# A change to a kernel

A Trainium2 kernel in Tile for eight cores. Each change is traced through the code before it is run; then its result is given, and at the end why.

## The inputs

From the reference program:

~~~python
kernel_name = 'mk_xattn_ffn_d2_seqx_r8_4420fe'
~~~

The reference program's inputs, by name, type and shape, before any split over the cores:

~~~text
x: bfloat16 [2, 256, 512]
ctx_4096: bfloat16 [2, 512, 512]
L0_xattn_x1_scale: bfloat16 [1]
L0_xattn_x1_zp: bfloat16 [1]
L0_xattn_x2_scale: bfloat16 [1]
L0_xattn_x2_zp: bfloat16 [1]
L0_ffn_c1_w: bfloat16 [16, 512]
L0_ffn_c2_w: bfloat16 [1792, 16]
L0_ffn_w1: bfloat16 [1792, 512]
L0_ffn_w2t: bfloat16 [1792, 512]
L1_xattn_Wq: bfloat16 [512, 4096]
L1_xattn_bq: bfloat16 [4096]
L1_xattn_Wkv: bfloat16 [512, 2048]
L1_xattn_bkv: bfloat16 [2048]
L1_xattn_Wo: bfloat16 [4096, 512]
L1_xattn_bo: bfloat16 [512]
L1_ffn_route_w: bfloat16 [8, 512]
L1_ffn_A: bfloat16 [8, 16, 512]
L1_ffn_Bw: bfloat16 [8, 512, 16]
~~~

## The kernel

This version passes the check below.

~~~python
import numpy as np
import concourse.bass as bass
from concourse import mybir
from concourse.masks import make_identity
F32 = mybir.dt.float32
F16 = mybir.dt.float16
BF16 = mybir.dt.bfloat16
ALU = mybir.AluOpType
ACTF = mybir.ActivationFunctionType
AX = mybir.AxisListType
MAGIC = 12582912.0
EPS = 1e-5
RSQ = ACTF.Abs_reciprocal_sqrt
GROUPS = [list(range(8))]
def input_shard_spec():
    eight = ("core_a", "core_b", "hbm")
    return {
        "x": ("core_a", ("core_b", "hbm"), None),
        "L1_xattn_Wq": (None, eight),
        "L1_xattn_bq": (eight,),
    }
def kernel(tc, ins, outs):
    nc = tc.nc
    out = outs[0]
    with (
        tc.sbuf_pool(name="w", bufs=1) as wp,
        tc.sbuf_pool(name="a", bufs=1) as ap_,
        tc.sbuf_pool(name="r", bufs=3) as rp,
        tc.psum_pool(name="ps", bufs=1) as pp,
    ):
        with tc.manual_schedule():
            last = body(tc, nc, ins, wp, ap_, rp, pp)
        full = out[:, :, :].rearrange("b s n -> (b s) n").rearrange("(r p) n -> p r n", p=64)
        for i, eng in enumerate((nc.sync, nc.scalar)):
            eng.dma_start(out=full[:, :, i * 256 : (i + 1) * 256], in_=last[i][:])
def body(tc, nc, ins, wp, ap_, rp, pp):
    def mm_bank(shape=(128, 512), dt=F32, name="mm"):
        return pp.tile(list(shape), dt, name=name, tag="mm", bufs=4)
    def pt_bank(shape, dt, name="pt"):
        return pp.tile(list(shape), dt, name=name, tag="pt", bufs=2)
    def o_bank(shape, dt=F32, name="o"):
        return pp.tile(list(shape), dt, name=name, tag="o", bufs=1)
    def sb(shape, dt, name):
        return ap_.tile(list(shape), dt, name=name)
    x = ins["x"]
    ctx = ins["ctx_4096"]
    sc = sb([128, 4], BF16, "sc")
    xn = sb([64, 512], BF16, "xn")
    nc.sync.dma_start(out=xn[:], in_=x[0])
    def load_scalar(eng, i, nme):
        eng.dma_start(
            out=sc[:, i : i + 1],
            in_=ins["L0_xattn_" + nme][:].rearrange("(o f) -> o f", o=1).to_broadcast([128, 1]),
        )
    load_scalar(nc.scalar, 0, "x1_scale")
    load_scalar(nc.scalar, 2, "x2_scale")
    load_scalar(nc.gpsimd, 1, "x1_zp")
    load_scalar(nc.gpsimd, 3, "x2_zp")
    c1d = sb([32, 512], BF16, "c1d")
    nc.vector.memset(c1d[:], 0.0)
    nc.scalar.dma_start(out=c1d[0:16], in_=ins["L0_ffn_c1_w"][:, :])
    wz = sb([128, 512], F16, "wz")
    nc.vector.memset(wz[:], 0.0)
    dum = o_bank([128, 512], F32, "dum")
    def keep_warm(n):
        for _ in range(n):
            nc.tensor.matmul(dum[:], lhsT=wz[:, 0:128], rhs=wz[:], start=True, stop=True)
    TA, TB = (0, 3), (3, 7)
    w2src = ins["L0_ffn_w2t"][:, :].rearrange("(h t p) n -> p h t n", p=128, h=2)
    w2 = {}
    for pc, (t0, t1) in enumerate((TA, TB)):
        for h in range(2):
            w2[pc, h] = wp.tile([128, t1 - t0, 512], BF16, name=f"w2_{pc}{h}")
    def load_w2(pc, h):
        t0, t1 = (TA, TB)[pc]
        nc.sync.dma_start(out=w2[pc, h][:], in_=w2src[:, h, t0:t1, :])
    load_w2(0, 0)
    pid = nc.sync.partition_id()
    bsel = pid // 4
    ctxn = sb([128, 4, 512], BF16, "ctxn")
    ctxT = [wp.tile([128, 4, 512], BF16, name=f"ctxT{i}") for i in range(2)]
    nc.sync.dma_start(out=ctxn[:], in_=ctx[bass.ds(bsel, 1)].rearrange("b (k p) n -> p (b k) n", p=128))
    c2n = sb([128, 14, 16], BF16, "c2n")
    nc.sync.dma_start(out=c2n[:], in_=ins["L0_ffn_c2_w"][:, :].rearrange("(p t) r -> p t r", t=14))
    w1T = wp.tile([128, 4, 1792], BF16, name="w1T")
    nc.sync.dma_start_transpose(out=w1T[:], in_=ins["L0_ffn_w1"][:, :])
    for pc, h in ((1, 0), (1, 1), (0, 1)):
        load_w2(pc, h)
    wk = wp.tile([128, 4, 128], BF16, name="wk")
    wv = wp.tile([128, 4, 128], BF16, name="wv")
    wkv = ins["L1_xattn_Wkv"][:, :].rearrange("(k p) n -> p k n", p=128)
    nc.sync.dma_start(out=wk[:], in_=wkv[:, :, bass.ds(pid * 128, 128)])
    ctxo = sb([128, 4, 512], BF16, "ctxo")
    nc.sync.dma_start(out=ctxo[:], in_=ctx[bass.ds(1 - bsel, 1)].rearrange("b (k p) n -> p (b k) n", p=128))
    nc.sync.dma_start(out=wv[:], in_=wkv[:, :, bass.ds(pid * 128 + 1024, 128)])
    bkv = ins["L1_xattn_bkv"]
    bk = sb([128, 1], BF16, "bk")
    bv = sb([128, 1], BF16, "bv")
    bq = sb([128, 4], BF16, "bq")
    bo = sb([128, 4], BF16, "bo")
    wq = [wp.tile([128, 4, 256], BF16, name=f"wq{i}") for i in range(2)]
    wqsrc = ins["L1_xattn_Wq"][:, :].rearrange("(k p) n -> p k n", p=128)
    with nc.allow_non_contiguous_dma(reason="small bias columns"):
        nc.sync.dma_start(out=bk[:], in_=bkv[bass.ds(pid * 128, 128)].rearrange("(p o) -> p o", o=1))
        nc.sync.dma_start(out=bv[:], in_=bkv[bass.ds(pid * 128 + 1024, 128)].rearrange("(p o) -> p o", o=1))
        nc.sync.dma_start(out=bq[:], in_=ins["L1_xattn_bq"][:].rearrange("(h p) -> p h", p=128))
    nc.sync.dma_start(out=wq[0][:], in_=wqsrc[:, :, 0:256])
    apid = nc.scalar.partition_id()
    absel = apid // 4
    vpid = nc.vector.partition_id()
    vbsel = vpid // 4
    ones16 = sb([128, 128], F16, "ones16")
    nc.vector.memset(ones16[:], 1.0 / 512.0)
    mhalf = sb([64, 1], F32, "mhalf")
    nc.vector.memset(mhalf[:], -0.5)
    epst = sb([128, 1], F32, "epst")
    nc.vector.memset(epst[:], EPS)
    warm = sb([128, 1], F32, "warm")
    nc.scalar.activation(warm[:], epst[:], RSQ)
    id16 = sb([128, 128], F16, "id16")
    make_identity(nc, id16[:])
    idb = sb([128, 128], BF16, "idb")
    make_identity(nc, idb[:])
    st = sb([64, 6], F32, "st")
    nc.vector.bn_stats(st[:], xn[:])
    mv = sb([64, 2], F32, "mv")
    nc.vector.bn_aggr(mv[:], st[:])
    rs1 = sb([64, 1], F32, "rs1")
    nc.vector.tensor_scalar(mv[:, 1:2], mv[:, 1:2], EPS, None, ALU.add)
    nc.gpsimd.tensor_tensor(rs1[:], mv[:, 1:2], mhalf[:], ALU.pow)
    c2d = sb([128, 14, 64], BF16, "c2d")
    nc.gpsimd.memset(c2d[:], 0.0)
    nc.gpsimd.tensor_copy(c2d[:, :, 0:16], c2n[:])
    nc.gpsimd.tensor_copy(c2d[:, :, 32:48], c2n[:])
    scf = sb([128, 2], F32, "scf")
    nc.vector.tensor_copy(scf[:], sc[:, 0:2])
    s1, z1 = scf[:, 0:1], scf[:, 1:2]
    is1 = sb([128, 1], F32, "is1")
    nc.vector.reciprocal(is1[:], s1)
    u1 = sb([64, 512], F32, "u1")
    nc.vector.tensor_scalar(u1[:], xn[:], mv[:, 0:1], rs1[:], ALU.subtract, ALU.mult)
    scf2 = sb([128, 2], F32, "scf2")
    nc.vector.tensor_copy(scf2[:], sc[:, 2:4])
    s2, z2 = scf2[:, 0:1], scf2[:, 1:2]
    is2 = sb([128, 1], F32, "is2")
    nc.vector.reciprocal(is2[:], s2)
    nz2 = sb([128, 128], F16, "nz2")
    nc.vector.tensor_scalar(nz2[:], ones16[:], z2, -512.0, ALU.mult, ALU.mult)
    s12 = sb([128, 1], F32, "s12")
    nc.vector.tensor_mul(s12[:], s1, s2)
    nc.vector.tensor_scalar(u1[:], u1[:], is1[0:64], z1[0:64], ALU.mult, ALU.add)
    nc.vector.tensor_scalar(u1[:], u1[:], MAGIC, MAGIC, ALU.add, ALU.max)
    q1n = sb([64, 512], F16, "q1n")
    nc.vector.tensor_scalar(q1n[:], u1[:], MAGIC + 255.0, MAGIC, ALU.min, ALU.subtract)
    keep_warm(3)
    xps = pt_bank([128, 4, 64], BF16, "xps")
    for k in range(4):
        nc.tensor.transpose(xps[:, k, :], xn[:, k * 128 : (k + 1) * 128], idb[0:64, 0:64])
    xT = sb([128, 4, 64], BF16, "xT")
    nc.scalar.copy(xT[:], xps[:])
    keep_warm(6)
    c1j = sb([32, 512], F32, "c1j")
    c1m = sb([32, 1], F32, "c1m")
    nc.scalar.activation(c1j[:], c1d[:], ACTF.Identity, scale=-1.0 / 512.0, accum_out=c1m[:])
    c1hl = sb([32, 2, 512], F16, "c1hl")
    u2 = [sb([128, 512], F32, f"u2_{k}") for k in range(4)]
    q2 = [sb([128, 512], F16, f"q2_{k}") for k in range(4)]
    nc.scalar.activation(c1j[:], c1d[:], ACTF.Identity, bias=c1m[:])
    nc.gpsimd.tensor_copy(c1hl[:, 0], c1j[:])
    nc.gpsimd.tensor_sub(c1hl[:, 1], c1j[:], c1hl[:, 0])
    for k in range(3):
        nc.scalar.activation(u2[k][:], ctxn[:, k], ACTF.Relu, bias=z2, scale=is2[:])
    nc.vector.tensor_scalar(u2[3][:], ctxn[:, 3], is2[:], z2, ALU.mult, ALU.add)
    q1ps = pt_bank([128, 4, 64], F16, "q1ps")
    for k in range(4):
        nc.tensor.transpose(q1ps[:, k, :], q1n[:, k * 128 : (k + 1) * 128], id16[0:64, 0:64])
    q1T = sb([128, 4, 64], F16, "q1T")
    nc.vector.tensor_scalar(q1T[:], q1ps[:], z1, None, ALU.subtract)
    c2T = sb([64, 1792], BF16, "c2T")
    c2v = c2T[:].rearrange("r (p t) -> r t p", t=14)
    c2ps = []
    for h in range(2):
        ps = mm_bank([64, 7, 128], BF16, "c2ps")
        for t in range(7):
            nc.tensor.transpose(ps[:, t, :], c2d[:, 7 * h + t, :], idb[:])
        c2ps.append(ps)
    def ctx_transposes(kk, src):
        cps = pt_bank([128, 2, 512], BF16, "cps")
        for k in range(2):
            for c in range(4):
                nc.tensor.transpose(
                    cps[:, k, c * 128 : (c + 1) * 128],
                    src[:, c, (2 * kk + k) * 128 : (2 * kk + k + 1) * 128], idb[:],
                )
        return cps
    x1ps = mm_bank([128, 4, 64], F32, "x1ps")
    for n in range(4):
        for k in range(4):
            nc.tensor.matmul(
                x1ps[:, n, :], lhsT=nz2[:], rhs=q1T[:, k, :], start=(n == 0 and k == 0), stop=False,
                skip_group_check=True,
            )
    c1T = sb([128, 2, 4, 64], F16, "c1T")
    nmag = sb([128, 1], F32, "nmag")
    nc.gpsimd.memset(nmag[:], -MAGIC)
    def round_in(k):
        if k == 3:
            nc.vector.tensor_scalar(u2[k][:], u2[k][:], 0.0, 255.0, ALU.max, ALU.min)
        else:
            nc.vector.tensor_scalar(u2[k][:], u2[k][:], 255.0, MAGIC, ALU.min, ALU.add)
    def round_out(k):
        if k == 1:
            nc.scalar.activation(q2[k][:], u2[k][:], ACTF.Identity, bias=nmag[:])
        elif k == 3:
            nc.vector.tensor_scalar(q2[k][:], u2[k][:], MAGIC, MAGIC, ALU.add, ALU.subtract)
        else:
            nc.vector.tensor_scalar(q2[k][:], u2[k][:], MAGIC, None, ALU.subtract)
    round_in(0)
    round_in(3)
    round_in(1)
    round_out(0)
    round_out(1)
    round_in(2)
    round_out(3)
    round_out(2)
    c1ps = mm_bank([128, 2, 4, 32], F16, "c1ps")
    for k in (0, 1, 3, 2):
        if k == 1:
            for j in range(2):
                for kk in range(4):
                    nc.tensor.transpose(c1ps[:, j, kk, :], c1hl[:, j, kk * 128 : (kk + 1) * 128], id16[0:32, 0:32])
        for n in range(4):
            nc.tensor.matmul(
                x1ps[:, n, :], lhsT=q2[k][:, n * 128 : (n + 1) * 128], rhs=q1T[:, k, :],
                start=False, stop=(k == 2), skip_group_check=True,
            )
    cps = [ctx_transposes(0, ctxn)]
    keep_warm(1)
    nc.scalar.copy(
        c1T[:].rearrange("p j k (d s) -> p (j k) d s", d=2),
        c1ps[:].rearrange("p j k s -> p (j k) s").unsqueeze(2).to_broadcast([128, 8, 2, 32]),
    )
    for h in range(2):
        nc.scalar.copy(c2v[:, 7 * h : 7 * h + 7, :], c2ps[h][:])
    nc.scalar.copy(ctxT[0][:, 0:2, :], cps[0][:])
    x1T = sb([128, 4, 64], F32, "x1T")
    nc.vector.scalar_tensor_tensor(x1T[:], x1ps[:], s12[:], xT[:], ALU.mult, ALU.add)
    xall = sb([128, 8, 4, 64], F16, "xall")
    rec = [wp.tile([128, 8, 64], F16, name=f"rec{h}") for h in range(4)]
    oall = [wp.tile([64, 8, 256], BF16, name=f"oall{i}") for i in range(2)]
    shared = [xall[:], *[r[:] for r in rec], *[o[:] for o in oall]]
    x1h = sb([128, 4, 64], F16, "x1h")
    nc.vector.tensor_copy(x1h[:], x1T[:])
    x1l = sb([128, 4, 64], F16, "x1l")
    nc.vector.tensor_sub(x1l[:], x1T[:], x1h[:])
    rps = o_bank([64, 64], F32, "rps")
    mps = pp.tile([128, 64], F32, name="mps", tag="acc", bufs=1)
    for j, xx, first, last in ((0, x1h, True, False), (1, x1h, False, False), (None, x1h, True, False), (0, x1l, False, True), (None, x1l, False, True)):
        for k in range(4):
            dst, w = (mps, ones16[:]) if j is None else (rps, c1T[:, j, k, :])
            nc.tensor.matmul(dst[:], lhsT=w, rhs=xx[:, k, :], start=(first and k == 0), stop=(last and k == 3))
    cps.append(ctx_transposes(1, ctxn))
    R = sb([64, 64], F16, "R")
    nc.vector.tensor_copy(R[:], rps[:])
    nc.vector.tensor_sub(R[32:64], rps[32:64], R[32:64])
    x1c = sb([128, 4, 64], F16, "x1c")
    nc.vector.tensor_tensor(x1c[:], x1T[:], mps[:].unsqueeze(1).to_broadcast([128, 4, 64]), ALU.subtract)
    sq1 = sb([128, 4, 64], BF16, "sq1")
    nc.scalar.activation(sq1[:], x1c[:], ACTF.Square)
    nc.scalar.copy(ctxT[0][:, 2:4, :], cps[1][:])
    inter = []
    for pc, (t0, t1) in enumerate((TA, TB)):
        it = mm_bank([128, (t1 - t0) * 128], F32, f"inter{pc}")
        for h in range(2):
            nc.tensor.matmul(
                it[h * 64 : (h + 1) * 64, :], lhsT=R[:],
                rhs=c2T[:, h * 896 + t0 * 128 : h * 896 + t1 * 128], start=True, stop=True,
            )
        inter.append(it)
    masks, bmax = [], []
    for pc, it in enumerate(inter):
        nb = it.shape[1] // 32
        bm = sb([128, nb], F32, f"bmax{pc}")
        nc.vector.tensor_reduce(bm[:], it[:].rearrange("p (b s) -> p b s", s=32), AX.X, ALU.max)
        bmax.append(bm)
    for pc, it in enumerate(inter):
        nb = it.shape[1] // 32
        mask = sb([128, nb, 32], F16, f"mask{pc}")
        nc.vector.tensor_tensor(
            mask[:], it[:].rearrange("p (b s) -> p b s", s=32), bmax[pc][:].unsqueeze(2).to_broadcast([128, nb, 32]),
            ALU.is_equal,
        )
        masks.append(mask)
    mTs = {}
    def mask_transposes(pc):
        t0, t1 = (TA, TB)[pc]
        mflat = masks[pc][:].rearrange("p b s -> p (b s)")
        mT = pt_bank([128, t1 - t0, 128], F16, "mT")
        for t in range(t1 - t0):
            nc.tensor.transpose(mT[:, t, :], mflat[:, t * 128 : (t + 1) * 128], id16[:])
        mTs[pc] = mT
    hp = [mm_bank([128, 7, 64], F32, "hps") for h in range(2)]
    def h_tiles(h, t0, t1):
        for t in range(t0, t1):
            for k in range(4):
                c = (7 * h + t) * 128
                nc.tensor.matmul(
                    hp[h][:, t, :], lhsT=w1T[:, k, c : c + 128], rhs=x1c[:, k, :],
                    start=(k == 0), stop=(k == 3),
                )
    h_tiles(0, 0, 4)
    vps = o_bank([128, 64], F32, "vps")
    for k in range(4):
        nc.tensor.matmul(vps[:], lhsT=ones16[:], rhs=sq1[:, k, :], start=(k == 0), stop=(k == 3))
    rs2 = sb([128, 64], F32, "rs2")
    h_tiles(0, 4, 7)
    h_tiles(1, 0, 4)
    mask_transposes(0)
    h_tiles(1, 4, 7)
    mask_transposes(1)
    G, Hs = {}, {}
    for h in range(2):
        Hs[h] = sb([128, 7, 64], F16, f"Hs{h}")
        nc.scalar.activation(Hs[h][:], hp[h][:], ACTF.Relu)
        if h == 0:
            nc.scalar.activation(rs2[:], vps[:], RSQ, bias=epst[:])
        for pc in (h, 1 - h):
            t0, t1 = (TA, TB)[pc]
            g = sb([128, t1 - t0, 64], F16, f"G{pc}{h}")
            nc.vector.tensor_tensor(g[:], mTs[pc][:, :, h * 64 : (h + 1) * 64], Hs[h][:, t0:t1, :], ALU.mult)
            G[pc, h] = g
    fps = mm_bank([128, 4, 64], F32, "fps")
    for i, (pc, h) in enumerate(((0, 0), (1, 0), (1, 1), (0, 1))):
        nt = G[pc, h].shape[1]
        for t in range(nt):
            for n in range(4):
                nc.tensor.matmul(
                    fps[:, n, :], lhsT=w2[pc, h][:, t, n * 128 : (n + 1) * 128], rhs=G[pc, h][:, t, :],
                    start=(i == 0 and t == 0 and n == 0), stop=(i == 3 and t == nt - 1), skip_group_check=True,
                )
    with tc.collective(replica_groups=GROUPS, shared_outs=shared, sems=7) as cc:
        SCALE = 1.0 / float(np.sqrt(128.0))
        KT = wp.tile([128, 2, 512], F16, name="KT")
        V = wp.tile([128, 2, 4, 128], F16, name="V")
        bqs = sb([128, 4], F32, "bqs")
        def k_proj(i, kps=None, k0=0, k1=4):
            kps = kps or mm_bank(name="kps")
            for k in range(k0, k1):
                nc.tensor.matmul(kps[:], lhsT=wk[:, k, :], rhs=ctxT[i][:, k, :], start=(k == 0), stop=(k == 3))
            return kps
        def k_out(kps, bb):
            nc.scalar.activation(
                KT[:, bass.ds(bb, 1), :].rearrange("p b s -> p (b s)"), kps[:], ACTF.Identity, bias=bk[:]
            )
        def v_proj(i, vp=None, s0=0, s1=4):
            vp = vp or mm_bank([128, 4, 128], name="vp")
            for s in range(s0, s1):
                for k in range(4):
                    nc.tensor.matmul(
                        vp[:, s, :], lhsT=ctxT[i][:, k, s * 128 : (s + 1) * 128], rhs=wv[:, k, :],
                        start=(k == 0), stop=(k == 3),
                    )
            return vp
        def v_out(vp, bb):
            nc.vector.tensor_copy(
                V[:, bass.ds(bb, 1), :, :].rearrange("p b s d -> p (b s d)"), vp[:].rearrange("p s d -> p (s d)")
            )
        kps0 = k_proj(0, None, 0, 2)
        x2h = sb([128, 4, 64], F16, "x2h")
        f0 = sb([128, 4, 64], F32, "f0")
        nc.vector.tensor_tensor(f0[:], fps[:], rs2[:].unsqueeze(1).to_broadcast([128, 4, 64]), ALU.mult)
        nc.vector.tensor_add(x2h[:], f0[:], x1T[:])
        x2q = sb([128, 4, 64], BF16, "x2q")
        nc.scalar.activation(x2q[:], x2h[:], ACTF.Square)
        m3 = pp.tile([128, 64], F32, name="m3", tag="acc", bufs=1)[:]
        v3 = o_bank([128, 64], F32, "v3")[:]
        for k in range(4):
            nc.tensor.matmul(m3, lhsT=ones16[:], rhs=x2h[:, k, :], start=(k == 0), stop=(k == 3))
        k_proj(0, kps0, 2, 3)
        for k in range(4):
            nc.tensor.matmul(v3, lhsT=ones16[:], rhs=x2q[:, k, :], start=(k == 0), stop=(k == 3))
        k_proj(0, kps0, 3, 4)
        msq = sb([128, 64], F32, "msq")
        nc.scalar.activation(msq[:], m3, ACTF.Square)
        var3 = sb([128, 64], F32, "var3")
        nc.vector.tensor_sub(var3[:], v3, msq[:])
        x2c = sb([128, 4, 64], F32, "x2c")
        nc.vector.tensor_tensor(x2c[:], x2h[:], m3.unsqueeze(1).to_broadcast([128, 4, 64]), ALU.subtract)
        rs3 = sb([128, 64], F32, "rs3")
        nc.scalar.activation(rs3[:], var3[:], RSQ, bias=epst[:])
        xn3 = sb([128, 4, 64], F16, "xn3")
        nc.vector.tensor_tensor(xn3[:], x2c[:], rs3[:].unsqueeze(1).to_broadcast([128, 4, 64]), ALU.mult)
        inc = cc.remote_dma_broadcast_einops(xall[:], xn3[:], remote_sem=cc.sems[0], repeat="R p k t -> S p R k t")
        cc.wait_inc(cc.sems[0], inc, acquire=[xall[:]])
        cpo = [ctx_transposes(i, ctxo) for i in range(2)]
        nc.scalar.copy(ctxT[1][:, 0:2, :], cpo[0][:])
        nc.vector.tensor_copy(ctxT[1][:, 2:4, :], cpo[1][:])
        x2T = sb([128, 4, 64], F32, "x2T")
        nc.gpsimd.tensor_add(x2T[:], f0[:], x1T[:])
        vp0 = v_proj(0)
        nc.scalar.activation(warm[:], rs3[:, 0:1], ACTF.Exp)
        wosrc = ins["L1_xattn_Wo"][:, :].rearrange("(r g p) n -> g p r n", p=128, g=4)
        wo = [wp.tile([128, 8, 512], BF16, name=f"wo{h}") for h in range(4)]
        an = sb([128, 512], BF16, "an")
        rn = sb([8, 512], BF16, "rn")
        bwn = sb([128, 8, 64], BF16, "bwn")
        nc.gpsimd.memset(wq[1][0:1, 0, 0:1], 0.0)
        nc.sync.dma_start(out=wq[1][:], in_=wqsrc[:, :, 256:512])
        nc.sync.dma_start(out=an[:], in_=ins["L1_ffn_A"][:, :, :].rearrange("e r d -> (e r) d"))
        nc.sync.dma_start(out=rn[:], in_=ins["L1_ffn_route_w"][:, :])
        nc.sync.dma_start(out=wo[0][:], in_=wosrc[0])
        nc.sync.dma_start(out=wo[1][:], in_=wosrc[1])
        nc.sync.dma_start(
            out=bwn[:], in_=ins["L1_ffn_Bw"][:, :, :].rearrange("e (p t) r -> p e (t r)", t=4)
        )
        with nc.allow_non_contiguous_dma(reason="small bias columns"):
            nc.sync.dma_start(out=bo[:], in_=ins["L1_xattn_bo"][:].rearrange("(h p) -> p h", p=128))
        nc.sync.dma_start(out=wo[2][:], in_=wosrc[2])
        nc.sync.dma_start(out=wo[3][:], in_=wosrc[3])
        k_out(kps0, absel)
        nc.vector.tensor_scalar(bqs[:], bq[:], SCALE, None, ALU.mult)
        v_out(vp0, vbsel)
        kps1 = k_proj(1)
        k_out(kps1, 1 - absel)
        means = {}
        accs = []
        mone = sb([128, 1], F32, "mone")
        nc.vector.memset(mone[:], -1.0)
        incs, QT, OT, units, pairs = {}, {}, {}, {}, {}
        def q_proj(h, k0=0, k1=4):
            if h == 0:
                for b in range(2):
                    QT[h, b] = mm_bank([128, 256], name="qps")
                    for k in range(4):
                        nc.tensor.matmul(
                            QT[h, b][:], lhsT=wq[0][:, k, 0:128], rhs=xall[:, 4 * b : 4 * b + 4, k, :],
                            start=(k == 0), stop=(k == 3),
                        )
                return
            if k0 == 0:
                QT[h] = mm_bank([128, 8, 64], name="qps")
            qps = QT[h]
            for k in range(k0, k1):
                nc.tensor.matmul(
                    qps[:], lhsT=wq[h // 2][:, k, (h % 2) * 128 : (h % 2 + 1) * 128], rhs=xall[:, :, k, :],
                    start=(k == 0), stop=(k == 3),
                )
        def q_out(h):
            if h == 0:
                for b in range(2):
                    qb = rp.tile([128, 256], F16, name=f"QTs{b}", bufs=1)
                    if b == 0:
                        nc.vector.tensor_scalar(qb[:], QT[h, b][:], bq[:, h : h + 1], SCALE, ALU.add, ALU.mult)
                    else:
                        nc.scalar.activation(qb[:], QT[h, b][:], ACTF.Identity, bias=bqs[:, h : h + 1], scale=SCALE)
                    QT[h, b] = qb[:]
                return
            q = rp.tile([128, 512], F16, name="QT", bufs=2)
            src = QT[h][:].rearrange("p r t -> p (r t)")
            nc.scalar.activation(q[:], src, ACTF.Identity, bias=bqs[:, h : h + 1], scale=SCALE)
            for b in range(2):
                QT[h, b] = q[:, b * 256 : (b + 1) * 256]
        def where(u):
            return u // 4, (u // 2) % 2, u % 2
        def stage_s(u):
            h, b, qt = where(u)
            sps = mm_bank(name="sps")
            nc.tensor.matmul(sps[:], lhsT=QT[h, b][:, qt * 128 : (qt + 1) * 128], rhs=KT[:, b, :], start=True, stop=True)
            units[u] = sps
        def stage_m(u):
            sps = units[u]
            nm = rp.tile([128, 1], F32, name="nm", bufs=4)
            nc.vector.tensor_reduce(nm[:], sps[:], AX.X, ALU.max, negate=True)
            units[u] = (sps, nm)
        def stage_e(u):
            sps, nm = units[u]
            P = rp.tile([128, 512], F16, name="P", bufs=4)
            sm = rp.tile([128, 1], F32, name="sm", bufs=4)
            nc.scalar.activation(P[:], sps[:], ACTF.Exp, bias=nm[:], accum_out=sm[:])
            units[u] = (P, sm)
        def stage_r(u):
            P, sm = units[u]
            rs = rp.tile([128, 1], F32, name="rs", bufs=4)
            if u in POOL_R:
                nc.gpsimd.tensor_tensor(rs[:], sm[:], mone[:], ALU.pow)
            else:
                nc.vector.reciprocal(rs[:], sm[:])
            units[u] = (P, rs)
        def stage_n(u):
            P, rs = units[u]
            Pn = rp.tile([128, 512], F16, name="Pn", bufs=3)
            if u in POOL_N:
                nc.gpsimd.tensor_tensor(Pn[:], P[:], rs[:].to_broadcast([128, 512]), ALU.mult)
            else:
                nc.vector.tensor_scalar(Pn[:], P[:], rs[:], None, ALU.mult)
            units[u] = Pn
        POOL_N = (7, 9, 11, 13)
        POOL_R = POOL_N
        whole = {}
        def stage_t(u):
            h, b, qt = where(u)
            if qt == 0:
                ptp = pt_bank([128, 4, 256], F16, "ptp")
                pairs[h, b] = [ptp[:, m, :] for m in range(4)]
                whole[h, b] = ptp
            Pn = units[u]
            for m in range(4):
                nc.tensor.transpose(pairs[h, b][m][:, qt * 128 : (qt + 1) * 128], Pn[:, m * 128 : (m + 1) * 128], id16[:])
        def stage_c(h, b):
            pts = rp.tile([128, 4, 256], F16, name="pts", bufs=2)
            eng = nc.scalar.copy if b == 1 and h < 2 else nc.vector.tensor_copy
            eng(pts[:], whole[h, b][:])
            pairs[h, b] = [pts[:, m, :] for m in range(4)]
        def stage_o(h, b):
            pts = pairs[h, b]
            ops_ = o_bank([128, 256], name="ops")
            for m in range(4):
                nc.tensor.matmul(ops_[:], lhsT=V[:, b, m, :], rhs=pts[m], start=(m == 0), stop=(m == 3))
            pairs[h, b] = ops_
        def stage_w(h, b):
            ops_ = pairs[h, b]
            if b == 0:
                OT[h] = rp.tile([128, 8, 64], F16, name="OT", bufs=4)
            dst, src = OT[h][:, b * 4 : (b + 1) * 4, :], ops_[:].rearrange("p (r t) -> p r t", t=64)
            if b == 1:
                nc.scalar.activation(dst, src, ACTF.Identity, bias=bv[:])
            else:
                nc.vector.tensor_scalar(dst, src, bv[:], None, ALU.add)
            if b == 1:
                incs[h] = cc.remote_dma_broadcast_einops(
                    rec[h][:], OT[h][:], remote_sem=cc.sems[1 + h], rearrange="R p S t -> S p R t"
                )
        def wo_piece(h, r0, r1):
            if not accs:
                accs.append(pp.tile([128, 4, 64], F32, name="acc", tag="acc", bufs=1))
            acc = accs[0]
            if r0 == 0:
                cc.wait_inc(cc.sems[1 + h], incs[h], acquire=[rec[h][:]])
            for r in range(r0, r1):
                for n in range(4):
                    nc.tensor.matmul(
                        acc[:, n, :], lhsT=wo[h][:, r, n * 128 : (n + 1) * 128], rhs=rec[h][:, r, :],
                        start=(h == 0 and r == 0 and n == 0), stop=(h == 3 and r == 7), skip_group_check=True,
                    )
        art = sb([128, 4, 137], F16, "art")
        ac = sb([128, 512], F16, "ac")
        rc = sb([8, 512], F16, "rc")
        bwc = sb([128, 4, 128], BF16, "bwc")
        bwT = sb([128, 128, 4], BF16, "bwT")
        x2b = sb([128, 4, 64], F32, "x2b")
        def side_work(_):
            f = sb([8, 256], F32, "rf")
            nc.gpsimd.tensor_add(f[:], rn[:, 0:256], rn[:, 256:512])
            w = 128
            while w:
                nc.gpsimd.tensor_add(f[:, 0:w], f[:, 0:w], f[:, w : 2 * w])
                w //= 2
            m = sb([8, 1], F32, "rm")
            nc.gpsimd.tensor_scalar(m[:], f[:, 0:1], -1.0 / 512.0, None, ALU.mult)
            nc.gpsimd.tensor_tensor(ac[:], an[:], am[:].to_broadcast([128, 512]), ALU.add)
            nc.gpsimd.tensor_tensor(rc[:], rn[:], m[:].to_broadcast([8, 512]), ALU.add)
            nc.gpsimd.memset(art[:, :, 136:137], 1.0 / 512.0)
            nc.gpsimd.tensor_copy(
                bwc[:].rearrange("p t (e r) -> p t e r", r=16), bwn[:].rearrange("p e (t r) -> p t e r", r=16)
            )
            nc.gpsimd.tensor_tensor(x2b[:], x2T[:], bo[:].unsqueeze(2).to_broadcast([128, 4, 64]), ALU.add)
        ft = {}
        def ffn_transposes(u):
            if u in (3, 4, 5, 6):
                if u == 3:
                    ft[0] = pp.tile([128, 4, 136], F16, name="aps", tag="acc", bufs=1)
                aps, k = ft[0], u - 3
                nc.tensor.transpose(aps[:, k, 0:128], ac[:, k * 128 : (k + 1) * 128], id16[:])
                nc.tensor.transpose(aps[:, k, 128:136], rc[:, k * 128 : (k + 1) * 128], id16[0:8, 0:8])
            if u == 7:
                nc.scalar.copy(art[:, :, 0:136], ft[0][:])
            if u in (8, 9):
                if u == 8:
                    ft[1] = pp.tile([128, 4, 128], BF16, name="bps", tag="acc", bufs=1)
                for t in range(2 * (u - 8), 2 * (u - 7)):
                    nc.tensor.transpose(ft[1][:, t, :], bwc[:, t, :], idb[:])
            if u == 9:
                nc.scalar.copy(bwT[:].rearrange("p o t -> p t o"), ft[1][:])
        vp1 = pp.tile([128, 4, 128], F32, name="vp1", tag="acc", bufs=1)
        q_proj(0)
        q_out(0)
        am = sb([128, 1], F32, "am")
        anj = sb([128, 512], BF16, "anj")
        nc.scalar.activation(anj[:], an[:], ACTF.Identity, scale=-1.0 / 512.0, accum_out=am[:])
        stage_s(0)
        stage_s(1)
        stage_s(2)
        q_proj(1)
        side_work(0)
        stage_m(0)
        stage_m(1)
        stage_e(0)
        stage_r(0)
        stage_n(0)
        stage_e(1)
        stage_m(2)
        v_proj(1, vp1, 0, 1)
        stage_t(0)
        stage_r(1)
        stage_n(1)
        stage_s(3)
        v_proj(1, vp1, 1, 2)
        q_out(1)
        stage_e(2)
        stage_m(3)
        stage_t(1)
        stage_s(4)
        v_proj(1, vp1, 2, 3)
        for u in range(14):
            h, b, qt = where(u)
            if u > 1:
                stage_t(u)
            if 0 < u < 12:
                stage_s(u + 4)
            if u > 0:
                stage_e(u + 2)
                if u + 1 not in POOL_R:
                    stage_r(u + 1)
                if u + 3 < 16:
                    stage_m(u + 3)
                if u + 1 not in POOL_N:
                    stage_n(u + 1)
                if u + 2 in POOL_R:
                    stage_r(u + 2)
                    stage_n(u + 2)
            if u == 1:
                v_proj(1, vp1, 3, 4)
                nc.scalar.copy(
                    V[:, bass.ds(1 - absel, 1), :, :].rearrange("p b s d -> p (b s d)"),
                    vp1[:].rearrange("p s d -> p (s d)"),
                )
            if u == 13:
                stage_r(15)
                stage_n(15)
            if qt == 1:
                stage_c(h, b)
                if u > 1:
                    ph, pb, _ = where(u - 2)
                    stage_w(ph, pb)
            if qt == 0 and u > 0:
                ph, pb, _ = where(u - 1)
                stage_o(ph, pb)
            if 0 < u < 8 and u % 4 < 3:
                q_proj(u // 4 + 2, (0, 2, 3)[u % 4] if u > 3 else (0, 0, 2)[u % 4], (2, 3, 4)[u % 4] if u > 3 else (0, 2, 4)[u % 4])
            if u in (2, 6):
                q_out(u // 4 + 2)
            ffn_transposes(u)
            if u >= 10:
                for hr in range(3 * (u - 10), 3 * (u - 9)):
                    wo_piece(hr // 8, hr % 8, hr % 8 + 1)
        OT3 = rp.tile([128, 8, 64], F16, name="OT", bufs=4)
        tails, pls, opl = [], [], []
        for qt, parts in ((0, ((0, 4),)), (1, ((0, 2), (2, 4)))):
            for m0, m1 in parts:
                ptl = mm_bank([128, m1 - m0, 128], F16, "ptl")
                for m in range(m0, m1):
                    nc.tensor.transpose(ptl[:, m - m0, :], units[14 + qt][:, m * 128 : (m + 1) * 128], id16[:])
                pl = rp.tile([128, m1 - m0, 128], F16, name=f"pl{qt}{m0}", bufs=1)
                (nc.vector.tensor_copy if m0 == 0 and qt else nc.scalar.copy)(pl[:], ptl[:])
                pls += [pl[:, m, :] for m in range(m1 - m0)]
        stage_o(3, 0)
        for qt in range(2):
            ops_ = pt_bank([128, 128], F32, name="opl")
            for m in range(4):
                nc.tensor.matmul(ops_[:], lhsT=V[:, 1, m, :], rhs=pls[4 * qt + m], start=(m == 0), stop=(m == 3))
            opl.append(ops_)
        nc.vector.tensor_scalar(
            OT3[:, 0:4, :], pairs[3, 0][:].rearrange("p (r t) -> p r t", t=64), bv[:], None, ALU.add
        )
        for qt in range(2):
            nc.scalar.activation(
                OT3[:, 4 + 2 * qt : 6 + 2 * qt, :], opl[qt][:].rearrange("p (r t) -> p r t", t=64), ACTF.Identity, bias=bv[:]
            )
        incs[3] = cc.remote_dma_broadcast_einops(
            rec[3][:], OT3[:], remote_sem=cc.sems[4], rearrange="R p S t -> S p R t"
        )
        wo_piece(1, 4, 8)
        wo_piece(2, 0, 8)
        wo_piece(3, 0, 8)
        x3h = sb([128, 4, 64], F16, "x3h")
        nc.vector.tensor_add(x3h[:], accs[0][:], x2b[:])
        x3q = sb([128, 4, 64], BF16, "x3q")
        nc.scalar.activation(x3q[:], x3h[:], ACTF.Square)
        rps4 = mm_bank([64, 9], F32, "rps4")
        for k in range(4):
            nc.tensor.matmul(rps4[:], lhsT=x3h[:, k, :], rhs=art[:, k, 128:137], start=(k == 0), stop=(k == 3))
        hps4 = mm_bank([128, 64], F32, "hps4")
        for k in range(4):
            nc.tensor.matmul(hps4[:], lhsT=art[:, k, 0:128], rhs=x3h[:, k, :], start=(k == 0), stop=(k == 3))
        v4 = o_bank([64, 1], F32, "v4")
        for k in range(4):
            nc.tensor.matmul(v4[:], lhsT=x3q[:, k, :], rhs=ones16[:, 0:1], start=(k == 0), stop=(k == 3))
        x3ps = mm_bank([64, 512], F32, "x3ps")
        for k in range(4):
            nc.tensor.matmul(
                x3ps[:, k * 128 : (k + 1) * 128], lhsT=x3h[:, k, :], rhs=id16[:], start=True, stop=True
            )
        mx = sb([64, 1], F32, "mx")
        nc.vector.tensor_reduce(mx[:], rps4[:, 0:8], AX.X, ALU.max)
        hot = sb([64, 8, 16], F16, "hot")
        nc.vector.tensor_scalar(
            hot[:], rps4[:, 0:8].unsqueeze(2).to_broadcast([64, 8, 16]), mx[:], None, ALU.is_equal
        )
        hT = sb([128, 64], F32, "hT")
        nc.scalar.copy(hT[:], hps4[:])
        mq = sb([64, 1], F32, "mq")
        nc.scalar.activation(mq[:], rps4[:, 8:9], ACTF.Square)
        x3n = sb([64, 512], F32, "x3n")
        nc.scalar.copy(x3n[:], x3ps[:])
        whps = pt_bank([128, 64], F16, "whps")
        nc.tensor.transpose(whps[:], hot[:].rearrange("p e r -> p (e r)"), id16[0:64, 0:64])
        whT = sb([128, 64], F16, "whT")
        nc.vector.tensor_tensor(whT[:], whps[:], hT[:], ALU.mult)
        iv4 = sb([64, 1], F32, "iv4")
        nc.vector.scalar_tensor_tensor(iv4[:], v4[:], EPS, mq[:], ALU.add, ALU.subtract)
        nc.vector.reciprocal(iv4[:], iv4[:])
        nc.vector.tensor_mul(iv4[:], iv4[:], mx[:])
        bwf = bwT[:].rearrange("p o t -> p (o t)")
        fin = [mm_bank([64, 256], F32, f"fin{i}") for i in range(2)]
        for i in range(2):
            nc.tensor.matmul(fin[i][:], lhsT=whT[:], rhs=bwf[:, i * 256 : (i + 1) * 256], start=True, stop=True)
        for i in range(2):
            of = sb([64, 256], BF16, f"of{i}")
            nc.vector.scalar_tensor_tensor(
                of[:], fin[i][:], iv4[:], x3n[:, i * 256 : (i + 1) * 256], ALU.mult, ALU.add
            )
            inc = cc.remote_dma_broadcast_einops(
                oall[i][:], of[:], remote_sem=cc.sems[5 + i], repeat="R p f -> S p R f"
            )
            cc.wait_inc(cc.sems[5 + i], inc, acquire=[oall[i][:]])
    return oall
~~~

## The check

Each version is built for the chip and then run in the instruction-level simulator with its race detector on. The run must end, and the outputs must be finite and agree with the reference within bounds. A version can fail by a data race, a semaphore race, a deadlock, NaN or inf, wrong values, a read of memory that it has not written, or a refusal by the build. The simulator fills memory that was never written with NaN and refuses most reads of bytes that still belong to an earlier tile. Tile gives a tile its slot at its first write; tiles of one tag take their slots in the order in which the code first writes them, while other ready work may be reordered; a deadlock over slots is found when the kernel is built.

## Change 1, to the kernel above

~~~diff
--- before.py
+++ after.py
@@ -424,8 +424,6 @@
         k_out(kps1, 1 - absel)
         means = {}
         accs = []
-        mone = sb([128, 1], F32, "mone")
-        nc.vector.memset(mone[:], -1.0)
         incs, QT, OT, units, pairs = {}, {}, {}, {}, {}
         def q_proj(h, k0=0, k1=4):
             if h == 0:
@@ -481,10 +479,7 @@
         def stage_r(u):
             P, sm = units[u]
             rs = rp.tile([128, 1], F32, name="rs", bufs=4)
-            if u in POOL_R:
-                nc.gpsimd.tensor_tensor(rs[:], sm[:], mone[:], ALU.pow)
-            else:
-                nc.vector.reciprocal(rs[:], sm[:])
+            nc.vector.reciprocal(rs[:], sm[:])
             units[u] = (P, rs)
         def stage_n(u):
             P, rs = units[u]
@@ -495,41 +490,34 @@
                 nc.vector.tensor_scalar(Pn[:], P[:], rs[:], None, ALU.mult)
             units[u] = Pn
         POOL_N = (7, 9, 11, 13)
-        POOL_R = POOL_N
-        whole = {}
+        pts, PT, ops = {}, {}, {}
         def stage_t(u):
+            PT[u] = pt_bank([128, 4, 128], F16, "ptp")
+            for m in range(4):
+                nc.tensor.transpose(PT[u][:, m, :], units[u][:, m * 128 : (m + 1) * 128], id16[:])
+        def stage_c(u):
+            pts[u] = rp.tile([128, 4, 128], F16, name="pts", bufs=4)
+            (nc.vector.tensor_copy if u % 2 else nc.scalar.copy)(pts[u][:], PT[u][:])
+        def stage_o(u):
             h, b, qt = where(u)
             if qt == 0:
-                ptp = pt_bank([128, 4, 256], F16, "ptp")
-                pairs[h, b] = [ptp[:, m, :] for m in range(4)]
-                whole[h, b] = ptp
-            Pn = units[u]
+                ops[h, b] = o_bank([128, 256], name="ops")
             for m in range(4):
-                nc.tensor.transpose(pairs[h, b][m][:, qt * 128 : (qt + 1) * 128], Pn[:, m * 128 : (m + 1) * 128], id16[:])
-        def stage_c(h, b):
-            pts = rp.tile([128, 4, 256], F16, name="pts", bufs=2)
-            eng = nc.scalar.copy if b == 1 and h < 2 else nc.vector.tensor_copy
-            eng(pts[:], whole[h, b][:])
-            pairs[h, b] = [pts[:, m, :] for m in range(4)]
-        def stage_o(h, b):
-            pts = pairs[h, b]
-            ops_ = o_bank([128, 256], name="ops")
-            for m in range(4):
-                nc.tensor.matmul(ops_[:], lhsT=V[:, b, m, :], rhs=pts[m], start=(m == 0), stop=(m == 3))
-            pairs[h, b] = ops_
+                nc.tensor.matmul(
+                    ops[h, b][:, qt * 128 : (qt + 1) * 128], lhsT=V[:, b, m, :], rhs=pts[u][:, m, :],
+                    start=(m == 0), stop=(m == 3),
+                )
         def stage_w(h, b):
-            ops_ = pairs[h, b]
             if b == 0:
                 OT[h] = rp.tile([128, 8, 64], F16, name="OT", bufs=4)
-            dst, src = OT[h][:, b * 4 : (b + 1) * 4, :], ops_[:].rearrange("p (r t) -> p r t", t=64)
+            dst, src = OT[h][:, b * 4 : (b + 1) * 4, :], ops[h, b][:].rearrange("p (r t) -> p r t", t=64)
+            nc.vector.tensor_scalar(dst, src, bv[:], None, ALU.add)
             if b == 1:
-                nc.scalar.activation(dst, src, ACTF.Identity, bias=bv[:])
-            else:
-                nc.vector.tensor_scalar(dst, src, bv[:], None, ALU.add)
-            if b == 1:
-                incs[h] = cc.remote_dma_broadcast_einops(
-                    rec[h][:], OT[h][:], remote_sem=cc.sems[1 + h], rearrange="R p S t -> S p R t"
-                )
+                send_heads(h)
+        def send_heads(h):
+            incs[h] = cc.remote_dma_broadcast_einops(
+                rec[h][:], OT[h][:], remote_sem=cc.sems[1 + h], rearrange="R p S t -> S p R t"
+            )
         def wo_piece(h, r0, r1):
             if not accs:
                 accs.append(pp.tile([128, 4, 64], F32, name="acc", tag="acc", bufs=1))
@@ -574,10 +562,9 @@
                 nc.tensor.transpose(aps[:, k, 128:136], rc[:, k * 128 : (k + 1) * 128], id16[0:8, 0:8])
             if u == 7:
                 nc.scalar.copy(art[:, :, 0:136], ft[0][:])
-            if u in (8, 9):
-                if u == 8:
-                    ft[1] = pp.tile([128, 4, 128], BF16, name="bps", tag="acc", bufs=1)
-                for t in range(2 * (u - 8), 2 * (u - 7)):
+            if u == 8:
+                ft[1] = mm_bank([128, 4, 128], BF16, "bps")
+                for t in range(4):
                     nc.tensor.transpose(ft[1][:, t, :], bwc[:, t, :], idb[:])
             if u == 9:
                 nc.scalar.copy(bwT[:].rearrange("p o t -> p t o"), ft[1][:])
@@ -608,78 +595,71 @@
         q_out(1)
         stage_e(2)
         stage_m(3)
+        stage_c(0)
         stage_t(1)
         stage_s(4)
         v_proj(1, vp1, 2, 3)
-        for u in range(14):
+        for u in range(1, 14):
             h, b, qt = where(u)
             if u > 1:
                 stage_t(u)
-            if 0 < u < 12:
+            stage_o(u - 1)
+            if u < 12:
                 stage_s(u + 4)
-            if u > 0:
-                stage_e(u + 2)
-                if u + 1 not in POOL_R:
-                    stage_r(u + 1)
-                if u + 3 < 16:
-                    stage_m(u + 3)
-                if u + 1 not in POOL_N:
-                    stage_n(u + 1)
-                if u + 2 in POOL_R:
-                    stage_r(u + 2)
-                    stage_n(u + 2)
+            stage_e(u + 2)
+            if u + 1 not in POOL_N:
+                stage_r(u + 1)
+            if u + 3 < 16:
+                stage_m(u + 3)
+            if u + 1 not in POOL_N:
+                stage_n(u + 1)
+            if u + 2 in POOL_N:
+                stage_r(u + 2)
+                stage_n(u + 2)
             if u == 1:
                 v_proj(1, vp1, 3, 4)
                 nc.scalar.copy(
                     V[:, bass.ds(1 - absel, 1), :, :].rearrange("p b s d -> p (b s d)"),
                     vp1[:].rearrange("p s d -> p (s d)"),
                 )
-            if u == 13:
-                stage_r(15)
-                stage_n(15)
-            if qt == 1:
-                stage_c(h, b)
-                if u > 1:
-                    ph, pb, _ = where(u - 2)
-                    stage_w(ph, pb)
-            if qt == 0 and u > 0:
+            stage_c(u)
+            if qt == 0:
                 ph, pb, _ = where(u - 1)
-                stage_o(ph, pb)
-            if 0 < u < 8 and u % 4 < 3:
+                stage_w(ph, pb)
+            if u < 8 and u % 4 < 3:
                 q_proj(u // 4 + 2, (0, 2, 3)[u % 4] if u > 3 else (0, 0, 2)[u % 4], (2, 3, 4)[u % 4] if u > 3 else (0, 2, 4)[u % 4])
             if u in (2, 6):
                 q_out(u // 4 + 2)
             ffn_transposes(u)
-            if u >= 10:
-                for hr in range(3 * (u - 10), 3 * (u - 9)):
+            if u >= 9:
+                for hr in range(2 * (u - 9), 2 * (u - 8)):
                     wo_piece(hr // 8, hr % 8, hr % 8 + 1)
-        OT3 = rp.tile([128, 8, 64], F16, name="OT", bufs=4)
-        tails, pls, opl = [], [], []
-        for qt, parts in ((0, ((0, 4),)), (1, ((0, 2), (2, 4)))):
-            for m0, m1 in parts:
-                ptl = mm_bank([128, m1 - m0, 128], F16, "ptl")
-                for m in range(m0, m1):
-                    nc.tensor.transpose(ptl[:, m - m0, :], units[14 + qt][:, m * 128 : (m + 1) * 128], id16[:])
-                pl = rp.tile([128, m1 - m0, 128], F16, name=f"pl{qt}{m0}", bufs=1)
-                (nc.vector.tensor_copy if m0 == 0 and qt else nc.scalar.copy)(pl[:], ptl[:])
-                pls += [pl[:, m, :] for m in range(m1 - m0)]
-        stage_o(3, 0)
+        stage_r(15)
+        stage_n(15)
+        stage_t(14)
+        stage_o(13)
+        stage_c(14)
+        stage_w(3, 0)
+        tails, opl = [], []
+        for m0 in (0, 2):
+            ptl = mm_bank([128, 2, 128], F16, "ptl")
+            for m in range(m0, m0 + 2):
+                nc.tensor.transpose(ptl[:, m - m0, :], units[15][:, m * 128 : (m + 1) * 128], id16[:])
+            pl = rp.tile([128, 2, 128], F16, name=f"pl{m0}", bufs=1)
+            (nc.scalar.copy if m0 else nc.vector.tensor_copy)(pl[:], ptl[:])
+            tails += [pl[:, m, :] for m in range(2)]
         for qt in range(2):
-            ops_ = pt_bank([128, 128], F32, name="opl")
+            ops_ = mm_bank([128, 128], F32, "opl")
             for m in range(4):
-                nc.tensor.matmul(ops_[:], lhsT=V[:, 1, m, :], rhs=pls[4 * qt + m], start=(m == 0), stop=(m == 3))
+                rhs = tails[m] if qt else pts[14][:, m, :]
+                nc.tensor.matmul(ops_[:], lhsT=V[:, 1, m, :], rhs=rhs, start=(m == 0), stop=(m == 3))
             opl.append(ops_)
-        nc.vector.tensor_scalar(
-            OT3[:, 0:4, :], pairs[3, 0][:].rearrange("p (r t) -> p r t", t=64), bv[:], None, ALU.add
-        )
         for qt in range(2):
             nc.scalar.activation(
-                OT3[:, 4 + 2 * qt : 6 + 2 * qt, :], opl[qt][:].rearrange("p (r t) -> p r t", t=64), ACTF.Identity, bias=bv[:]
-            )
-        incs[3] = cc.remote_dma_broadcast_einops(
-            rec[3][:], OT3[:], remote_sem=cc.sems[4], rearrange="R p S t -> S p R t"
-        )
-        wo_piece(1, 4, 8)
+                OT[3][:, 4 + 2 * qt : 6 + 2 * qt, :], opl[qt][:].rearrange("p (r t) -> p r t", t=64), ACTF.Identity, bias=bv[:]
+            )
+        send_heads(3)
+        wo_piece(1, 2, 8)
         wo_piece(2, 0, 8)
         wo_piece(3, 0, 8)
         x3h = sb([128, 4, 64], F16, "x3h")
~~~

### Trace

1. Hunks, in the diff's order.
   - `mone` and its memset are removed.
   - `stage_r` always uses `nc.vector.reciprocal`.
   - `POOL_R` and `whole` go; dicts `pts, PT, ops` arrive.
   - `stage_t` takes one pt bank per unit, [128,4,128] F16.
   - `stage_c(u)` copies it to `pts` (bufs=4), on vector for odd u and scalar for even u.
   - `stage_o(u)` fills one half of `ops[h, b]` (tag o) per unit.
   - `stage_w` runs only on vector, and the send moves to `send_heads`.
   - `bps` moves from tag acc to tag mm.
   - `stage_c(0)` enters the prologue. The loop is `range(1, 14)` with `stage_o(u - 1)` near its top.
   - `wo_piece` starts at u=9, two pieces a trip.
   - The tail is rewritten: `ptl` and `opl` use mm, and the remaining call for h=1 is `wo_piece(1, 2, 8)`.

2. Are removed names still used? The printed uses of `mone` and `POOL_R` were in `stage_r` and the loop, and both are replaced. `OT3` and `pls` vanish together with their uses. `where`, `pairs` and `tails` remain defined. `nc.vector.reciprocal(rs[:], sm[:])` is an SBUF fp32 operation on VectorE, and `sm` comes from the Exp's `accum_out`. Legal.

3. Softmax order by unit. The prologue runs s(0..4), m(0..3), e(0..2), n(0) and n(1).
   - u=1: s(5), e(3), r(2), m(4), n(2).
   - u=5: e(7), r(6), m(8), n(6), then r(7) and n(7), because 7 is in `POOL_N`.
   - u=6: r(7) and n(7) are skipped.
   - u=13: e(15), r(14), n(14).
   - After the loop: r(15), n(15).
   
   Each unit gets r and n once, and each follows its e.

4. Do the rp rings hold? `Pn` has three buffers: at u=7, t(7) comes first, then n(8) and n(9), so two are live, and t(8) and t(9) follow. At the end n(14), n(15) and then t(14) leave two live. `P` has at most three live. `pts[u]` is written at trip u and read at u+1, and four buffers cover that. These rings do not stall on themselves.

5. Tag mm, four slots.
   - Prologue: sps0, sps1, sps2 and qps1 fill four. e(0) and e(1) free two before s(3).
   - u=2: sps4, sps5, qps2 and sps6 make four, and e(4) then frees one.
   - u=8: sps11, sps12 and `bps`.
   - u=9: s(13) is the fourth, and the slot it needs was freed by e(10) at u=8. `bps` is read at u=9.
   - Tail: two `ptl` and two `opl`. All sps are already consumed by e(15).
   
   No first write needs a fifth slot.

6. Tags pt, o and acc.
   - pt: t(u) and c(u) sit in the same trip, so one bank is live of two.
   - o: `ops[0,0]` is first written at u=1, gets its second half at u=2, and is read by w(0,0) at u=2. `ops[0,1]` starts at u=3. The last is `ops[3,0]`, started at u=13, with its second half and w(3,0) after the loop.
   - acc: `vp1` ends at u=1, `aps` is read at u=7, `acc` starts at u=9. `bps` no longer stands between them.

7. Does the second half of `ops` damage the first? Its m=0 `start` clears written-bits over the whole bank. The Trainium skill's PSUM page says that `first_mm` clears bits and not data, and the first half's group has already had its m=3. Columns 0:128 keep their sums.

8. Sends and waits. send_heads(0) is at u=4, (1) at u=8, (2) at u=12, (3) in the tail. `wo_piece` covers h=0 at u=9..12 (hr 0..7). At u=13 hr 8 and 9 are h=1, r 0 and 1, with the wait at r0==0. `wo_piece(1, 2, 8)` continues at r=2. Each wait follows its `incs[h]`, and no piece is doubled or lost.

9. Now the moved read of `V`. `stage_o(u)` has `lhsT=V[:, b, m, :]`, and its first call is `stage_o(u - 1)` in trip u=1, which is unit 0, so h=0, b=0. Who writes `V[:, 0]` before that? There are two writers:
   - `v_out(vp0, vbsel)`, into `V[:, bass.ds(vbsel, 1)]`, before the attention code;
   - the `nc.scalar.copy` into `V[:, bass.ds(1 - absel, 1), :, :]`, inside `if u == 1:`.
   
   With `vbsel = vpid // 4`, cores 0-3 have 0, so `v_out` fills batch 0 and the late copy fills batch 1. Cores 4-7 have 1: `v_out` fills batch 1, and batch 0 comes only from the late copy.

10. Order within trip u=1 after the change: `stage_o(0)`, s(5), e(3), r(2), m(4), n(2), `v_proj(1, vp1, 3, 4)`, then the copy into `V`. So the read is written ahead of the copy. Could reordering put the copy first? In code order the matmul is an earlier reader and the copy a later writer of the same bytes, so the dependency between them makes the copy wait for the read. Moreover the copy needs `vp1`'s last group, which TensorE issues after `stage_o(0)`, and the skill's TensorE page has matmuls start and finish in program order. On cores 4-7 the first half of `ops[0,0]` is therefore always computed from unfilled bytes.

11. Did the old order have this gap? There `stage_o(ph, pb)` needed `qt == 0 and u > 0`, so it first ran at u=2, after the copy of u=1. Moving the call to u=1 removed that margin. Does anything else write those bytes? `V` is a `wp` tile with its own name in a bufs=1 pool, and no printed line memsets it. On cores 4-7 `V[:, 0]` was never written, so the simulator's NaN fill is there. Unit 1 at u=2 reads it after the copy, so only unit 0 is hit.

12. Batch 1 elsewhere: `stage_o(2)` is the first with b=1, at u=3, after the copy. `KT` is filled for both batches by the two `k_out` calls before `stage_s(0)`. Only the one read is early.

13. Remaining: in the tail, `opl` uses `pts[14]` for qt=0 and `tails` for qt=1, both copied beforehand. `OT[3]` is made in `stage_w(3, 0)`, and its two other quarters are filled before `send_heads(3)`.

14. Weighing: slots, semaphores and accumulation close. The early read of `V[:, 0]` on cores 4-7 is certain on every schedule. The access itself is ordered against the copy, so it is no data race. The forecast is a failure by a read of never-written memory; the NaN that would spread from it into `ops[0,0]` is the consequence, and the less likely label.

Verdict before the run: it reads memory that it has not written, or goes out of bounds (chance of passing: 4 in 100).

### Result

The version read memory that it had not written, or went out of bounds.

~~~text
concourse.bass_interp.WorkerFailure: Worker process crashed during simulation: 5 (exit code 1), 6 (exit code 1), 7 (exit code 1), 8 (exit code 1)
Worker 5 raised RuntimeError: Attempt to read data for sbuf tensor V_545 (id: 87) accessed memory that's uninitialized
(The other workers' errors are in this exception's `raised`, and on stderr.)
~~~

## Trying a fix

Steps 9 to 11 found this fault. The message's sbuf tensor V_545 is `V`, and its failing workers 5, 6, 7 and 8 fit cores 4-7 counted from one, where `stage_o(0)` reads `V[:, 0]` before the late copy.

~~~diff
--- before.py
+++ after.py
@@ -604,4 +604,10 @@
             if u > 1:
                 stage_t(u)
+            if u == 1:
+                v_proj(1, vp1, 3, 4)
+                nc.scalar.copy(
+                    V[:, bass.ds(1 - absel, 1), :, :].rearrange("p b s d -> p (b s d)"),
+                    vp1[:].rearrange("p s d -> p (s d)"),
+                )
             stage_o(u - 1)
             if u < 12:
@@ -617,10 +623,4 @@
                 stage_r(u + 2)
                 stage_n(u + 2)
-            if u == 1:
-                v_proj(1, vp1, 3, 4)
-                nc.scalar.copy(
-                    V[:, bass.ds(1 - absel, 1), :, :].rearrange("p b s d -> p (b s d)"),
-                    vp1[:].rearrange("p s d -> p (s d)"),
-                )
             stage_c(u)
             if qt == 0:
~~~

The last `v_proj` group and the copy now precede `stage_o(0)` in code, so its read of `V` waits for both batches to be filled. The copy needs only earlier work, so no cycle arises. `vp1` stays in tag acc and the mm count still peaks at four. A second fault hidden by the early stop remains the main risk, though the rings and sends recount cleanly. Chance of passing: 90 in 100.

The patched version passed the check.

The run confirms that putting the last `v_proj` group and the copy ahead of `stage_o(0)` closes the fault, and no hidden second one appeared. Outputs agreed with the reference; the patched version was not run on a chip. This is a cure. It gives up an overlap: on TensorE `stage_s(5)` now stands behind `stage_o(0)`, which waits for the copy. `stage_s(5)` could be written before that block.

## Why change 1 failed

A dependency follows the written order, so a read placed before its only writer gets nothing from it. The failing run agrees with this.

In the passing kernel the first `stage_o` ran at u=2, after the copy of u=1, which protected both batches on every core.

A chip would be harmed by the failing version: unit 0's head output on cores 4-7 would use whatever SBUF held (not run).

The trace in hindsight. The forecast was right, by the right cause. Steps 9 to 11 decided it.

Step 6 has one false phrase: "t(u) and c(u) sit in the same trip". `stage_t(1)` is in the prologue and `stage_c(1)` in trip 1; still only one pt bank of two is live, since `stage_c(0)` comes before it. Step 4 is loose in the same way about `pts[u]`: `pts[0]` is written in the prologue and `pts[14]` after the loop; four buffers still cover them.

The failing run settles that four of eight workers crash and that worker 5 meets the unwritten read; the errors of the other three are not printed. That version reached simulation, so the build found no deadlock over the slots of steps 4 to 6. It did not test the sums of step 7 or the send counts of step 8. The patched version, which leaves those lines as they were, ran to its end with outputs within bounds, which bears both out. No step rested on left-out lines.

To carry over. When a pipelined stage is moved earlier, check for its first call that each operand slice is already written by lines above it, separately for each value of a core-dependent index such as `1 - absel`.
